# A change to a kernel

A Trainium2 kernel in raw Bass. Each change is traced through the code before it is run; then its result is given, and at the end why.

## The inputs

From the reference program:

~~~python
kernel_name = 'mk_adj_resnorm_d2_adj_r2_16d374'
_drawn_inputs = setup_inputs
def setup_inputs(seed: int=0):
    np.random.seed(seed)
    _w = jnp.asarray
    def _rec_inputs():
        import jax
        import jax.numpy as jnp
        _gk = jax.random.key(seed)
        x = -9.806e-05 + 1 * jax.random.normal(jax.random.fold_in(_gk, 1), (8192, 64), jnp.float32)
        _w = (1.0 + jnp.arange(8192, dtype=jnp.float32)) ** (-0.5)
        _w = _w / _w.mean()
        _pij = jnp.clip(0.000488281 * _w[:, None] * _w[None, :], 0.0, 1.0)
        _a = jax.random.uniform(jax.random.fold_in(_gk, 2), (8192, 8192)) < _pij
        adj = _a.astype(jnp.int32)
        return (x, adj)
    x, adj = _rec_inputs()
    def _L0_gnn_setup():
        import jax, jax.numpy as jnp
        import numpy as np
        ALPHA = 0.2
        MASK_VAL = -9000000000000000.0
        key = jax.random.key(seed)
        k1, k2, k3 = jax.random.split(key, 3)
        N, D = (4096, 64)
        h = jax.random.normal(k1, (N, D), dtype=jnp.float32)
        adj = jax.random.randint(k2, (N, N), 0, 2, dtype=jnp.int32)
        a = jax.random.normal(k3, (2 * D, 1), dtype=jnp.float32) * (1.414 / np.sqrt(D))
        return {'h': h, 'adj': adj, 'a': a}
    _L0_gnn_all = _L0_gnn_setup()
    _L0_gnn_in = {k: v for k, v in _L0_gnn_all.items() if k in ('a',)}
    del _L0_gnn_all
    def _L1_gnn_setup():
        import jax, jax.numpy as jnp
        import numpy as np
        N = 4096
        F_IN = 64
        F_OUT = 64
        NEG_SLOPE = 0.01
        MASK_FILL = -1000000000000.0
        key = jax.random.key(seed)
        k1, k2, k3, k4 = jax.random.split(key, 4)
        x = jax.random.normal(k1, (N, F_IN), dtype=jnp.float32)
        adj_matrix = jax.random.randint(k2, (N, N), 0, 2, dtype=jnp.int32)
        W = jax.random.normal(k3, (F_IN, F_OUT), dtype=jnp.float32) * (1.0 / np.sqrt(F_IN))
        a = jax.random.normal(k4, (2 * F_IN, 1), dtype=jnp.float32) * (1.0 / np.sqrt(2 * F_IN))
        return {'x': x, 'adj_matrix': adj_matrix, 'W': W, 'a': a}
    _L1_gnn_all = _L1_gnn_setup()
    _L1_gnn_in = {k: v for k, v in _L1_gnn_all.items() if k in ('W', 'a')}
    del _L1_gnn_all
    return {'x': x, 'adj': adj, 'L0_gnn_a': _L0_gnn_in['a'], 'L1_gnn_W': _L1_gnn_in['W'], 'L1_gnn_a': _L1_gnn_in['a']}
def setup_inputs(seed=0):
    import zlib
    import numpy as np
    out = dict(_drawn_inputs(seed))
    spreads = {}
    factors = {}
    for name, (base, spread) in spreads.items():
        noise = np.random.default_rng([zlib.crc32(name.encode()), seed]).standard_normal(out[name].shape)
        drawn = base * np.exp(spread * noise) if base else spread * noise
        out[name] = jnp.asarray(drawn.astype(out[name].dtype))
    for name, factor in factors.items():
        out[name] = (out[name] * factor).astype(out[name].dtype)
    return out
~~~

## The kernel

This version passes the check below.

~~~python
import numpy as np
import concourse.bass as bass
from concourse import mybir
from contextlib import ExitStack
FP32 = mybir.dt.float32
BF16 = mybir.dt.bfloat16
FP16 = mybir.dt.float16
INT16 = mybir.dt.int16
UINT16 = mybir.dt.uint16
INT32 = mybir.dt.int32
ALU = mybir.AluOpType
ACT = mybir.ActivationFunctionType
AX = mybir.AxisListType
P = 128
N = 8192
F = 64
FE = F + 1
BLOCKS = N // P
GROUPS = 8
GB = BLOCKS // GROUPS
GN = GB * P
JB = 4
BATCHES = BLOCKS // JB
UNROLL = 4
QUADS = BATCHES // UNROLL
CONSTS = 8 * 16
PARTS_PER_QUAD = GROUPS // QUADS
PARTS = 3
HALF = GB // 2
BANK = 512
HUGE = 2.0 ** 100
PLUS_BITS = 0x3C00
EPS = 1e-5
SLOPES = (0.2, 0.01)
ADJ_SLOTS, S1_SLOTS, S2_SLOTS = 4, 2, 4
SLOTS = (S1_SLOTS, S2_SLOTS)
LB = GROUPS * BATCHES
LAYER_FREES = 2 + 2 * GROUPS
SUM_AFTER = 0
ROOT_AFTER_XT = 5
ELU_AFTER, ROOT_AFTER = 6, 10
FREE = 1
FINISH_STEPS = (16, 17)
def build(nc, x_rows, x_cols, adj_t, a0_row, a0, a1, w, w_t, out):
    ctx = ExitStack()
    def sb(name, shape, dt=FP32):
        return ctx.enter_context(nc.sbuf_tensor(name, shape, dt))
    def sem(name):
        return ctx.enter_context(nc.semaphore(name))
    with ctx:
        x_sb = sb("x_sb", [P, BLOCKS, F])
        h_sb = sb("h_sb", [P, BLOCKS, FE])
        hs_sb = sb("hs_sb", [P, BLOCKS, 2, PARTS, FE], BF16)
        u_row = sb("u_row", [P, N])
        adj_sb = sb("adj_sb", [P, ADJ_SLOTS, JB, GN], BF16)
        sign_sb = sb("sign_sb", [P, S2_SLOTS, JB, GN], FP16)
        s1_sb = sb("s1_sb", [P, S1_SLOTS, JB, GN], BF16)
        s2_sb = sign_sb[:, :, :, :].bitcast(BF16)
        stage = sb("stage", [P, GB, 2, FE])
        stage_2 = sb("stage_2", [P, GB, 2, FE])
        num = stage_2[:, :, 0, :]
        tmp = stage_2[:, :, 1, :]
        xt_sb = s1_sb[:, :, :, :].rearrange("p k j i -> p (k j i)").bitcast(FP32)\
            .rearrange("p (c n) -> p c n", c=GROUPS)
        product = sign_sb[:, 2:4, :, :].rearrange("p k j i -> p (k j i)").bitcast(FP32)\
            .rearrange("p (b f) -> p b f", b=BLOCKS)
        hsum_group = sign_sb[:, 1, :, :].rearrange("p j i -> p (j i)").bitcast(FP32)[:, 0:GROUPS * FE]\
            .rearrange("p (c f) -> p c f", c=GROUPS)
        ident = sb("ident", [P, P])
        ones = sb("ones", [P, P])
        a_row = sb("a_row", [P, 2, F])
        a0_sb = sb("a0_sb", [P, 2])
        w_ext = sb("w_ext", [P, F + 2])
        a_wide = [sb("a0_wide", [P, P]), sb("a1_wide", [P, P])]
        a1_sb = sb("a1_sb", [F, 2])
        w_t_sb = sb("w_t_sb", [F, 2, F])
        uv = sb("uv", [P, BLOCKS, 2])
        v_huge = sb("v_huge", [P, BLOCKS])
        fac = sb("fac", [P, 4, BLOCKS])
        peak = sb("peak", [P, BLOCKS])
        vmax_part = sb("vmax_part", [P, 1])
        vmax_one = sb("vmax_one", [1, 1])
        vmax = sb("vmax", [P, 1])
        hsum_part = sb("hsum_part", [P, FE])
        hsum = sb("hsum", [P, FE])
        small = sb("small", [P, 6, GB])
        acc = ctx.enter_context(nc.psum_tensor("acc", [P, GB, BANK], FP32))
        consts_loaded = sem("consts_loaded")
        x_loaded = sem("x_loaded")
        xt_loaded = sem("xt_loaded")
        ident_made = sem("ident_made")
        adj_loaded = [sem(f"adj_loaded{i}") for i in range(ADJ_SLOTS)]
        w_projected = sem("w_projected")
        w_ready = sem("w_ready")
        xt_made = sem("xt_made")
        xt_copied = sem("xt_copied")
        u_made = sem("u_made")
        h_made = sem("h_made")
        v_ready = sem("v_ready")
        u_copied = sem("u_copied")
        h_copied = sem("h_copied")
        stat_in = sem("stat_in")
        stat_out = sem("stat_out")
        exp_in = sem("exp_in")
        exp_out = sem("exp_out")
        vector_step = sem("vector_step")
        parts_ready = sem("parts_ready")
        stage_filled = sem("stage_filled")
        part_made = sem("part_made")
        sign_ready = sem("sign_ready")
        adj_read = sem("adj_read")
        masks_ready = sem("masks_ready")
        masks_used = sem("masks_used")
        half_summed = sem("half_summed")
        first_copied = sem("first_copied")
        acc_free = sem("acc_free")
        mid_added = sem("mid_added")
        stage_read = sem("stage_read")
        elu_in = sem("elu_in")
        elu_out = sem("elu_out")
        norm_in = sem("norm_in")
        norm_ln = sem("norm_ln")
        norm_out = sem("norm_out")
        rows_ready = sem("rows_ready")
        out_sent = sem("out_sent")
        block = ctx.enter_context(nc.Block())
        def of_group(g):
            return bass.ds(g * GB, GB)
        sums = acc[:, :, 0:2 * PARTS * FE].rearrange("p b (s t f) -> p b s t f", s=2, t=PARTS)
        def u_banks(layer, c):
            first = 2 * (c % 4) if layer == 0 else 2 + 2 * (c % 2)
            return acc[:, first:first + 2, :]
        h_banks = acc[:, 6:8, :].rearrange("p r (m c) -> p r m c", m=HALF)
        @block.gpsimd
        def _(pool):
            pool.memset(ident[:, :], 0.0).then_inc(ident_made, 1)
            pool.wait_ge(ident_made, 1)
            pool.affine_select(out=ident[:, :], in_=ident[:, :], compare_op=ALU.not_equal, fill=1.0,
                               base=0, pattern=[[-1, P]], channel_multiplier=1).then_inc(ident_made, 1)
            def load(batch, k):
                pool.dma_start(adj_sb[:, k, :, :].rearrange("p j i -> p (j i)"),
                               adj_t[bass.ds(batch * P, P), :]).then_inc(adj_loaded[k], 16)
            pool.wait_ge(x_loaded, 16)
            pool.wait_ge(xt_loaded, 16)
            for layer in range(2):
                if layer == 0:
                    for k in range(ADJ_SLOTS):
                        load(k, k)
                with pool.Fori(1 - layer, LB // UNROLL) as q:
                    for k in range(UNROLL):
                        pool.wait_ge(adj_read, layer * LB + q * UNROLL + k + 1 - ADJ_SLOTS)
                        load(q * UNROLL + k, k)
        @block.sync
        def _(sp):
            for half in range(2):
                rows = slice(half * F, (half + 1) * F)
                sp.dma_start(a0_sb[rows, :], a0).then_inc(consts_loaded, 16)
                sp.dma_start(w_ext[rows, 0:F], w).then_inc(consts_loaded, 16)
                sp.dma_start(w_t_sb[:, half, :], w_t).then_inc(consts_loaded, 16)
            sp.dma_start(a1_sb[:, :], a1).then_inc(consts_loaded, 16)
            sp.dma_start(a_row[:, :, :].rearrange("p k f -> p (k f)"), a0_row.to_broadcast([P, 2 * F]))\
                .then_inc(consts_loaded, 16)
            sp.dma_start(x_sb[:, :, :], x_rows).then_inc(x_loaded, 16)
            with sp.Fori(0, GROUPS) as g:
                sp.wait_ge(rows_ready, FREE + GROUPS + g + 1)
                sp.dma_start(out[:, of_group(g), :], x_sb[:, of_group(g), :]).then_inc(out_sent, 16)
            sp.wait_ge(out_sent, 16 * GROUPS)
        @block.tensor
        def _(pe):
            pe.sem_inc(masks_used, S2_SLOTS)
            pe.wait_ge(consts_loaded, CONSTS)
            nc.tensor.matmul(acc[:, 7, 0:2], w_t_sb[:, :, :].rearrange("k r m -> k (r m)"), a1_sb[:, :],
                             start=True, stop=True).then_inc(w_projected, 1)
            pe.wait_ge(w_ready, 1)
            pe.wait_ge(ident_made, 2)
            def project_u(layer, c):
                for half in range(2):
                    rows = slice(half * F, (half + 1) * F)
                    ins = nc.tensor.matmul(u_banks(layer, c)[:, half, :], a_wide[layer][rows, :],
                                           xt_sb[rows, c, :], start=True, stop=True)
                ins.then_inc(u_made, 1)
            def transpose(c):
                pe.wait_ge(rows_ready, FREE + c + 1)
                for m in range(HALF):
                    ins = nc.tensor.transpose(
                        acc[:, c % 2, m * P:(m + 1) * P],
                        x_sb[:, c * GB + 2 * m:c * GB + 2 * m + 2, :].rearrange("p b f -> p (b f)"), ident[:, :])
                ins.then_inc(xt_made, 1)
            def project_h(c):
                for m in range(HALF):
                    for half in range(2):
                        rows = slice(half * F, (half + 1) * F)
                        ins = nc.tensor.matmul(h_banks[:, half, m, 0:F + 2], xt_sb[rows, c, m * P:(m + 1) * P],
                                               w_ext[rows, :], start=True, stop=True)
                ins.then_inc(h_made, 1)
            def prepare(layer):
                if layer == 0:
                    pe.wait_ge(xt_loaded, 16)
                    for c in range(GROUPS):
                        if c >= 4:
                            pe.wait_ge(u_copied, c - 3)
                        project_u(layer, c)
                else:
                    pe.wait_ge(acc_free, LAYER_FREES)
                    transpose(0)
                    transpose(1)
                    for c in range(GROUPS):
                        pe.wait_ge(xt_copied, c + 1)
                        if c >= 2:
                            pe.wait_ge(u_copied, GROUPS + c - 1)
                        project_u(layer, c)
                        if c >= 1:
                            pe.wait_ge(h_copied, 1 + c)
                        project_h(c)
                        if c + 2 < GROUPS:
                            transpose(c + 2)
                pe.wait_ge(stat_in, 2 * layer + 1)
                nc.tensor.transpose(acc[0:1, 0, 0:P], vmax_part[:, :], ident[:, :])
                nc.tensor.matmul(acc[:, 1, 0:FE], ones[:, :], hsum_part[:, :], start=True, stop=True)\
                    .then_inc(stat_out, 1)
                pe.wait_ge(stat_in, 2 * layer + 2)
                nc.tensor.matmul(acc[:, 0, P:P + 1], ones[0:1, :], vmax_one[:, :], start=True, stop=True)\
                    .then_inc(stat_out, 1)
            def quad(layer, g, q, first=False, last=False):
                for k in range(UNROLL):
                    batch = q * UNROLL + k
                    if k % 2 == 0:
                        pe.wait_ge(parts_ready, FREE + layer * GROUPS + PARTS_PER_QUAD * q + k // 2 + 1)
                    pe.wait_ge(masks_ready, layer * LB + g * BATCHES + batch + 1)
                    for b in range(GB):
                        if first and k == 0 and b % HALF == 0:
                            pe.wait_ge(acc_free, layer * LAYER_FREES + 2 * g + 1 + b // HALF)
                        for j in range(JB):
                            for s, mask in enumerate((s1_sb, s2_sb)):
                                ins = nc.tensor.matmul(
                                    acc[:, b, s * PARTS * FE:(s + 1) * PARTS * FE],
                                    mask[:, k % SLOTS[s], j, b * P:(b + 1) * P],
                                    hs_sb[:, bass.ds(batch * JB + j, 1), s, :, :].rearrange(
                                        "p o t f -> p (o t f)"),
                                    start=first and k == 0 and j == 0 and s == 0,
                                    stop=last and k == UNROLL - 1 and j == JB - 1 and s == 1,
                                    skip_group_check=True)
                        if last and k == UNROLL - 1 and b == HALF - 1:
                            ins.then_inc(half_summed, 1)
                    ins.then_inc(masks_used, 1)
            for layer in range(2):
                prepare(layer)
                with pe.Fori(0, GROUPS) as g:
                    quad(layer, g, 0, first=True)
                    with pe.Fori(1, QUADS - 1) as q:
                        quad(layer, g, q)
                    quad(layer, g, QUADS - 1, last=True)
        @block.scalar
        def _(act):
            def sign(layer, g, batch):
                k = batch % S2_SLOTS
                act.wait_ge(masks_used, layer * LB + g * BATCHES + batch + 1)
                first_target = (g + batch) * GN - batch * GN
                for j in range(JB):
                    ins = nc.scalar.activation(sign_sb[:, k, j, :], u_row[:, bass.ds(first_target, GN)], ACT.Sign,
                                               bias=v_huge[:, bass.ds(batch * JB + j, 1)])
                ins.then_inc(sign_ready, 1)
            def round_parts(layer, pair, part):
                for k, buffer in enumerate((stage, stage_2)):
                    act.wait_ge(stage_filled, 2 * PARTS * (layer * GROUPS // 2 + pair) + 2 * part + k + 1)
                    nc.scalar.copy(hs_sb[:, of_group(2 * pair + k), :, part, :], buffer[:, :, :, :])\
                        .then_inc(part_made if part < PARTS - 1 else parts_ready, 1)
            def copy_first(layer, g):
                done = layer * GROUPS + g
                act.wait_ge(stage_read, FREE + done)
                for half in range(2):
                    if half == 0:
                        act.wait_ge(half_summed, done + 1)
                    else:
                        act.wait_ge(masks_used, S2_SLOTS + layer * LB + (g + 1) * BATCHES)
                    banks = slice(half * HALF, (half + 1) * HALF)
                    nc.scalar.copy(stage[:, banks, :, :], sums[:, banks, :, 0, :]).then_inc(first_copied, 1)
            def elu_exp(g):
                act.wait_ge(elu_in, g + 1)
                nc.scalar.activation(num[:, :, 0:F], num[:, :, 0:F], ACT.Exp).then_inc(elu_out, 1)
            def norm_root(layer, g):
                done = layer * GROUPS + g
                act.wait_ge(norm_in, done + 1)
                nc.scalar.activation(small[:, 3, :], small[:, 2, :], ACT.Ln).then_inc(norm_ln, 1)
                act.wait_ge(norm_ln, done + 1)
                nc.scalar.activation(small[:, 3, :], small[:, 3, :], ACT.Exp, scale=-0.5).then_inc(norm_out, 1)
            for layer in range(2):
                if layer == 0:
                    act.dma_start(xt_sb, x_cols).then_inc(xt_loaded, 16)
                    act.wait_ge(x_loaded, 16)
                    nc.scalar.copy(h_sb[:, :, 0:F], x_sb[:, :, :]).then_inc(h_copied, 1)
                else:
                    for c in range(GROUPS):
                        act.wait_ge(xt_made, c + 1)
                        nc.scalar.copy(xt_sb[:, c, :], acc[:, c % 2, :]).then_inc(xt_copied, 1)
                        if c == ROOT_AFTER_XT:
                            norm_root(0, GROUPS - 1)
                act.wait_ge(u_copied, (layer + 1) * GROUPS)
                act.wait_ge(v_ready, layer + 1)
                sign(layer, 0, 0)
                act.wait_ge(exp_in, layer + 1)
                nc.scalar.activation(fac[:, :, :], fac[:, :, :], ACT.Exp).then_inc(exp_out, 1)
                for part in range(PARTS):
                    round_parts(layer, 0, part)
                for batch in range(BATCHES):
                    q, k = divmod(batch, UNROLL)
                    if batch > 0:
                        sign(layer, 0, batch)
                    if q < QUADS - 1 and k > 0:
                        round_parts(layer, q + 1, k - 1)
                with act.Fori(1, GROUPS) as g:
                    for batch in range(BATCHES):
                        sign(layer, g, batch)
                        if batch == SUM_AFTER + 1:
                            copy_first(layer, g - 1)
                        if batch == ELU_AFTER and layer == 1:
                            elu_exp(g - 1)
                        if batch == ROOT_AFTER:
                            norm_root(layer, g - 1)
                copy_first(layer, GROUPS - 1)
                if layer == 1:
                    elu_exp(GROUPS - 1)
                    norm_root(layer, GROUPS - 1)
        @block.vector
        def _(dve):
            count = [0]
            def link(ins, base=None):
                count[0] += 1
                ins.then_inc(vector_step, 1)
                dve.wait_ge(vector_step, count[0] if base is None else base + count[0])
            def wide(ap, n, dim=2):
                shape = [P, GB, n]
                return ap.unsqueeze(dim).to_broadcast(shape)
            tt, ts, stt = nc.vector.tensor_tensor, nc.vector.tensor_scalar, nc.vector.scalar_tensor_tensor
            for free in (stage_read, parts_ready, rows_ready):
                dve.sem_inc(free, FREE)
            nc.vector.memset(h_sb[:, :, F:FE], 1.0)
            nc.vector.memset(ones[:, :], 1.0)
            dve.wait_ge(consts_loaded, CONSTS)
            ts(a_wide[0][:, :], a0_sb[:, 0:1].to_broadcast([P, P]), HUGE, None, ALU.mult)
            dve.wait_ge(w_projected, 1)
            link(nc.vector.tensor_copy(w_ext[:, F:F + 2], acc[:, 7, 0:2]))
            ts(a_wide[1][:, :], w_ext[:, F:F + 1].to_broadcast([P, P]), HUGE, None, ALU.mult).then_inc(w_ready, 1)
            def keep_u(layer, c):
                dve.wait_ge(u_made, layer * GROUPS + c + 1)
                ts(u_row[:, c * GN:(c + 1) * GN].bitcast(INT32).rearrange("p (m r n) -> p r m n", m=HALF, r=2),
                   u_banks(layer, c).bitcast(INT32).rearrange("p r (m n) -> p r m n", m=HALF), -2, None,
                   ALU.bitwise_and).then_inc(u_copied, 1)
            def keep_h(c):
                blocks = of_group(c)
                dve.wait_ge(h_made, c + 1)
                nc.vector.tensor_copy(uv[:, blocks, :].rearrange("p (m r) c -> p r m c", r=2),
                                      h_banks[:, :, :, F:F + 2])
                nc.vector.tensor_copy(h_sb[:, blocks, 0:F].rearrange("p (m r) c -> p r m c", r=2),
                                      h_banks[:, :, :, 0:F]).then_inc(h_copied, 1)
            def sum_h(c):
                nc.vector.reduce_sum(hsum_group[:, c, :], h_sb[:, of_group(c), :].rearrange("p b f -> p f b"), AX.X)
            def multiply_a(k):
                link(tt(product, x_sb[:, :, :], a_row[:, k, :].unsqueeze(1).to_broadcast([P, BLOCKS, F]), ALU.mult))
            def prepare(layer):
                if layer == 0:
                    dve.wait_ge(x_loaded, 16)
                    multiply_a(0)
                    link(nc.vector.reduce_sum(uv[:, :, 0], product, AX.X))
                    keep_u(0, 0)
                    multiply_a(1)
                    keep_u(0, 1)
                    link(nc.vector.reduce_sum(uv[:, :, 1], product, AX.X))
                    keep_u(0, 2)
                    dve.wait_ge(h_copied, 1)
                    for c in range(GROUPS):
                        sum_h(c)
                        if c + 3 < GROUPS:
                            keep_u(0, c + 3)
                else:
                    finish = {0: scale, 1: mean_if_alone, 2: divide, 3: centre, 4: variance, 5: normalise}
                    for c in range(GROUPS):
                        if c in finish:
                            finish[c](0, GROUPS - 1, 0)
                        keep_u(1, c)
                        keep_h(c)
                        dve.wait_ge(h_copied, 1 + c + 1)
                        sum_h(c)
                link(ts(v_huge[:, :], uv[:, :, 1], HUGE, 2.0 ** -30, ALU.mult, ALU.add))
                v_bits = v_huge[:, :].bitcast(INT32)
                ts(v_bits, v_bits, 1, None, ALU.bitwise_or).then_inc(v_ready, 1)
                nc.vector.reduce_max(vmax_part[:, :], uv[:, :, 1], AX.X)
                nc.vector.reduce_sum(hsum_part[:, :], hsum_group[:, :, :].rearrange("p c f -> p f c"), AX.X)\
                    .then_inc(stat_in, 1)
                dve.wait_ge(stat_out, 2 * layer + 1)
                nc.vector.tensor_copy(hsum[:, :], acc[:, 1, 0:FE])
                nc.vector.reduce_max(vmax_one[:, :], acc[0:1, 0, 0:P], AX.X).then_inc(stat_in, 1)
                dve.wait_ge(stat_out, 2 * layer + 2)
                nc.vector.tensor_copy(vmax[:, :], acc[:, 0, P:P + 1]).then_inc(acc_free, 2)
                dve.wait_ge(acc_free, layer * LAYER_FREES + 2)
                ts(fac[:, 0, :], uv[:, :, 0], vmax[:, :], None, ALU.add)
                ts(fac[:, 1, :], uv[:, :, 0], vmax[:, :], SLOPES[layer], ALU.add, ALU.mult)
                ts(fac[:, 2, :], uv[:, :, 1], vmax[:, :], None, ALU.subtract)
                link(ts(fac[:, 3, :], uv[:, :, 1], vmax[:, :], SLOPES[layer], ALU.subtract, ALU.mult))
                link(tt(peak[:, :], fac[:, 0, :], fac[:, 1, :], ALU.max))
                tt(fac[:, 0, :], fac[:, 0, :], peak[:, :], ALU.subtract)
                tt(fac[:, 1, :], fac[:, 1, :], peak[:, :], ALU.subtract).then_inc(exp_in, 1)
                dve.wait_ge(exp_out, layer + 1)
            def multiply(layer, pair):
                for k, buffer in enumerate((stage, stage_2)):
                    blocks = of_group(2 * pair + k)
                    dve.wait_ge(parts_ready, FREE + layer * GROUPS + max(2 * pair + k - 1, 0))
                    tt(buffer[:, :, 0, :], h_sb[:, blocks, :], wide(fac[:, 2, blocks], FE), ALU.mult)
                    tt(buffer[:, :, 1, :], h_sb[:, blocks, :], wide(fac[:, 3, blocks], FE), ALU.mult)\
                        .then_inc(stage_filled, 1)
            def take_away(layer, pair, part):
                for k, buffer in enumerate((stage, stage_2)):
                    rounded = hs_sb[:, of_group(2 * pair + k), :, part, :]
                    dve.wait_ge(part_made, 2 * (PARTS - 1) * (layer * GROUPS // 2 + pair) + 2 * part + k + 1)
                    tt(buffer[:, :, :, :], buffer[:, :, :, :], rounded, ALU.subtract).then_inc(stage_filled, 1)
            def classify(layer, g, batch):
                t, k = layer * LB + g * BATCHES + batch, batch % ADJ_SLOTS
                adj = adj_sb[:, k, :, :].bitcast(INT16)
                kind = sign_sb[:, k, :, :].bitcast(INT16)
                dve.wait_ge(adj_loaded[k], 16 * (layer * LB // UNROLL + g * QUADS + batch // UNROLL + 1))
                dve.wait_ge(sign_ready, t + 1)
                tt(kind, adj, sign_sb[:, k, :, :].bitcast(UINT16), ALU.min).then_inc(adj_read, 1)
            def compare(layer, g, batch):
                t, k = layer * LB + g * BATCHES + batch, batch % S2_SLOTS
                kind = sign_sb[:, k, :, :].bitcast(INT16)
                dve.wait_ge(adj_read, t + 1)
                dve.wait_ge(masks_used, t + 1 + S2_SLOTS - S1_SLOTS)
                ts(s1_sb[:, batch % S1_SLOTS, :, :], kind, float(PLUS_BITS), None, ALU.is_equal)
                ts(s2_sb[:, k, :, :], kind, float(PLUS_BITS), None, ALU.is_gt).then_inc(masks_ready, 1)
            def add_parts(layer, g):
                for half in range(2):
                    banks = slice(half * HALF, (half + 1) * HALF)
                    dve.wait_ge(first_copied, 2 * (layer * GROUPS + g) + half + 1)
                    step = layer * GROUPS * 2 + 2 * g + half
                    tt(stage[:, banks, :, :], stage[:, banks, :, :], sums[:, banks, :, 1, :], ALU.add)\
                        .then_inc(mid_added, 1)
                    dve.wait_ge(mid_added, step + 1)
                    tt(stage[:, banks, :, :], stage[:, banks, :, :], sums[:, banks, :, 2, :], ALU.add)\
                        .then_inc(acc_free, 1)
            y, o = num[:, :, 0:F], tmp[:, :, 0:F]
            def scale(layer, g, base):
                rows = of_group(g)
                dve.wait_ge(acc_free, layer * LAYER_FREES + 2 + 2 * (g + 1))
                dve.wait_ge(rows_ready, FREE + layer * GROUPS + g)
                tt(num, stage[:, :, 0, :], wide(fac[:, 0, rows], FE), ALU.mult)
                link(tt(tmp, stage[:, :, 1, :], wide(fac[:, 1, rows], FE), ALU.mult), base)
                tt(num, num, tmp, ALU.add).then_inc(stage_read, 1)
            def mean_if_alone(layer, g, base):
                dve.wait_ge(stage_read, FREE + layer * GROUPS + g + 1)
                link(ts(small[:, 0, :], num[:, :, F], 0.0, None, ALU.is_equal), base)
                link(tt(tmp, wide(hsum[:, :], FE, 1), wide(small[:, 0, :], FE), ALU.mult), base)
                link(tt(num, num, tmp, ALU.add), base)
            def divide(layer, g, base):
                link(nc.vector.reciprocal(small[:, 1, :], num[:, :, F]), base)
                link(tt(o, num[:, :, 0:F], wide(small[:, 1, :], F), ALU.mult), base)
                if layer == 0:
                    link(stt(y, o, 0.0, x_sb[:, of_group(g), :], ALU.max, ALU.add), base)
                else:
                    ts(y, o, 0.0, None, ALU.min).then_inc(elu_in, 1)
            def elu(layer, g, base):
                if layer == 1:
                    dve.wait_ge(elu_out, g + 1)
                    link(stt(y, o, 0.0, y, ALU.max, ALU.add), base)
                    link(stt(y, y, -1.0, x_sb[:, of_group(g), :], ALU.add, ALU.add), base)
            def centre(layer, g, base):
                link(nc.vector.reduce_sum(small[:, 0, :], y, AX.X), base)
                link(ts(small[:, 1, :], small[:, 0, :], 1.0 / F, None, ALU.mult), base)
                link(tt(y, y, wide(small[:, 1, :], F), ALU.subtract), base)
            def variance(layer, g, base):
                link(tt(o, y, y, ALU.mult), base)
                link(nc.vector.reduce_sum(small[:, 0, :], o, AX.X), base)
                ts(small[:, 2, :], small[:, 0, :], 1.0 / F, EPS, ALU.mult, ALU.add).then_inc(norm_in, 1)
            def normalise(layer, g, base):
                root, t = small[:, 3, :], small[:, 4, :]
                dve.wait_ge(norm_out, layer * GROUPS + g + 1)
                link(tt(t, root, root, ALU.mult), base)
                link(tt(t, t, small[:, 2, :], ALU.mult), base)
                link(ts(t, t, -0.5, 1.5, ALU.mult, ALU.add), base)
                link(tt(small[:, 5, :], root, t, ALU.mult), base)
                tt(x_sb[:, of_group(g), :], num[:, :, 0:F], wide(small[:, 5, :], F), ALU.mult)\
                    .then_inc(rows_ready, 1)
            for layer in range(2):
                if layer == 1:
                    dve.wait_ge(masks_used, S2_SLOTS + LB)
                    dve.wait_ge(sign_ready, LB)
                prepare(layer)
                multiply(layer, 0)
                classify(layer, 0, 0)
                take_away(layer, 0, 0)
                compare(layer, 0, 0)
                take_away(layer, 0, 1)
                for batch in range(BATCHES):
                    q, k = divmod(batch, UNROLL)
                    if batch > 0:
                        classify(layer, 0, batch)
                        compare(layer, 0, batch)
                    if q < QUADS - 1 and k == 0:
                        multiply(layer, q + 1)
                    elif q < QUADS - 1 and k < PARTS:
                        take_away(layer, q + 1, k - 1)
                pieces = {1: scale, 2: mean_if_alone, 4: divide, 7: elu, 8: centre, 9: variance, 12: normalise}
                start, steps = count[0], FINISH_STEPS[layer]
                with dve.Fori(1, GROUPS) as g:
                    base = (g - 1) * steps
                    for batch in range(BATCHES):
                        classify(layer, g, batch)
                        if batch == SUM_AFTER + 1:
                            add_parts(layer, g - 1)
                        compare(layer, g, batch)
                        if batch in pieces:
                            pieces[batch](layer, g - 1, base)
                assert count[0] - start == steps
                count[0] = start + (GROUPS - 1) * steps
                add_parts(layer, GROUPS - 1)
                if layer == 1:
                    for piece in pieces.values():
                        piece(layer, GROUPS - 1, 0)
    return nc
def kernel(x, adj, L0_gnn_a, L1_gnn_W, L1_gnn_a):
    import concourse.bacc as bacc
    from concourse.bass_utils import run_bass_kernel_spmd
    x, adj, a0, w, a1 = (np.asarray(v) for v in (x, adj, L0_gnn_a, L1_gnn_W, L1_gnn_a))
    adj_t = adj.reshape(GROUPS, GN, BATCHES, JB, P).transpose(0, 2, 4, 3, 1)
    arrays = {
        "x_rows": x.reshape(BLOCKS, P, F).transpose(1, 0, 2),
        "x_cols": x.reshape(GROUPS, HALF, 2, P, F).transpose(2, 4, 0, 1, 3).reshape(2 * F, GROUPS, HALF * P),
        "adj_t": adj_t.reshape(GROUPS * BATCHES * P, JB * GN),
        "a0_row": a0.T,
        "a0": a0.reshape(2, F).T,
        "a1": a1.reshape(2, F).T,
        "w": w,
        "w_t": w.T,
    }
    arrays = {name: np.ascontiguousarray(v) for name, v in arrays.items()}
    nc = bacc.Bacc("TRN2", target_bir_lowering=False, num_devices=1)
    args = [nc.dram_tensor(name, v.shape, mybir.dt.from_np(v.dtype), kind="ExternalInput").ap()
            for name, v in arrays.items()]
    out = nc.dram_tensor("out", (P, BLOCKS, F), FP32, kind="ExternalOutput").ap()
    build(nc, *args, out)
    result = run_bass_kernel_spmd(nc, [arrays], core_ids=[0]).results[0]["out"]
    return result.transpose(1, 0, 2).reshape(N, F)
~~~

## The check

Each version is built for the chip and then run in the instruction-level simulator with its race detector on. The run must end, and the outputs must be finite and agree with the reference within bounds. A version can fail by a data race, a semaphore race, a deadlock, NaN or inf, wrong values, a read of memory that it has not written, or a refusal by the build. The simulator fills memory that was never written with NaN and refuses most reads of bytes that still belong to an earlier tile.

## Change 1, to the kernel above

~~~diff
--- before.py
+++ after.py
@@ -37,6 +37,7 @@
 LB = GROUPS * BATCHES
 LAYER_FREES = 2 + 2 * GROUPS
 SUM_AFTER = 0
+EARLY = 4
 ROOT_AFTER_XT = 5
 ELU_AFTER, ROOT_AFTER = 6, 10
 FREE = 1
@@ -50,7 +51,8 @@
     with ctx:
         x_sb = sb("x_sb", [P, BLOCKS, F])
         h_sb = sb("h_sb", [P, BLOCKS, FE])
-        hs_sb = sb("hs_sb", [P, BLOCKS, 2, PARTS, FE], BF16)
+        hs_flat = sb("hs_flat", [P, BLOCKS * 2 * PARTS * FE], BF16)
+        hs_sb = hs_flat[:, :].rearrange("p (b s t f) -> p b s t f", b=BLOCKS, s=2, t=PARTS)
         u_row = sb("u_row", [P, N])
         adj_sb = sb("adj_sb", [P, ADJ_SLOTS, JB, GN], BF16)
         sign_sb = sb("sign_sb", [P, S2_SLOTS, JB, GN], FP16)
@@ -60,12 +62,10 @@
         stage_2 = sb("stage_2", [P, GB, 2, FE])
         num = stage_2[:, :, 0, :]
         tmp = stage_2[:, :, 1, :]
-        xt_sb = s1_sb[:, :, :, :].rearrange("p k j i -> p (k j i)").bitcast(FP32)\
-            .rearrange("p (c n) -> p c n", c=GROUPS)
-        product = sign_sb[:, 2:4, :, :].rearrange("p k j i -> p (k j i)").bitcast(FP32)\
-            .rearrange("p (b f) -> p b f", b=BLOCKS)
-        hsum_group = sign_sb[:, 1, :, :].rearrange("p j i -> p (j i)").bitcast(FP32)[:, 0:GROUPS * FE]\
-            .rearrange("p (c f) -> p c f", c=GROUPS)
+        words = hs_flat[:, :].bitcast(FP32)
+        xt_sb = words[:, 0:N // 2].rearrange("p (c n) -> p c n", c=GROUPS)
+        product = words[:, N // 2:N].rearrange("p (b f) -> p b f", b=BLOCKS)
+        hsum_group = words[:, N:N + GROUPS * FE].rearrange("p (c f) -> p c f", c=GROUPS)
         ident = sb("ident", [P, P])
         ones = sb("ones", [P, P])
         a_row = sb("a_row", [P, 2, F])
@@ -97,6 +97,7 @@
         u_made = sem("u_made")
         h_made = sem("h_made")
         v_ready = sem("v_ready")
+        u_cleared = sem("u_cleared")
         u_copied = sem("u_copied")
         h_copied = sem("h_copied")
         stat_in = sem("stat_in")
@@ -252,14 +253,21 @@
                     quad(layer, g, QUADS - 1, last=True)
         @block.scalar
         def _(act):
+            def sign_block(layer, g, batch, j):
+                ins = nc.scalar.activation(
+                    sign_sb[:, batch % S2_SLOTS, j, :],
+                    u_row[:, bass.ds((g + batch) * GN - batch * GN, GN)], ACT.Sign,
+                    bias=v_huge[:, batch * JB + j:batch * JB + j + 1])
+                if j == JB - 1:
+                    ins.then_inc(sign_ready, 1)
             def sign(layer, g, batch):
-                k = batch % S2_SLOTS
                 act.wait_ge(masks_used, layer * LB + g * BATCHES + batch + 1)
-                first_target = (g + batch) * GN - batch * GN
                 for j in range(JB):
-                    ins = nc.scalar.activation(sign_sb[:, k, j, :], u_row[:, bass.ds(first_target, GN)], ACT.Sign,
-                                               bias=v_huge[:, bass.ds(batch * JB + j, 1)])
-                ins.then_inc(sign_ready, 1)
+                    sign_block(layer, g, batch, j)
+            def keep_u(layer, c):
+                act.wait_ge(u_made, layer * GROUPS + c + 1)
+                nc.scalar.copy(u_row[:, c * GN:(c + 1) * GN].rearrange("p (m r n) -> p r m n", m=HALF, r=2),
+                               u_banks(layer, c).rearrange("p r (m n) -> p r m n", m=HALF)).then_inc(u_copied, 1)
             def round_parts(layer, pair, part):
                 for k, buffer in enumerate((stage, stage_2)):
                     act.wait_ge(stage_filled, 2 * PARTS * (layer * GROUPS // 2 + pair) + 2 * part + k + 1)
@@ -290,24 +298,42 @@
                     act.wait_ge(x_loaded, 16)
                     nc.scalar.copy(h_sb[:, :, 0:F], x_sb[:, :, :]).then_inc(h_copied, 1)
                 else:
-                    for c in range(GROUPS):
-                        act.wait_ge(xt_made, c + 1)
-                        nc.scalar.copy(xt_sb[:, c, :], acc[:, c % 2, :]).then_inc(xt_copied, 1)
+                    early = [(batch, j) for batch in range(EARLY) for j in range(JB)]
+                    act.wait_ge(sign_ready, LB)
+                    for c in range(GROUPS + 1):
+                        if c < GROUPS:
+                            act.wait_ge(xt_made, c + 1)
+                            nc.scalar.copy(xt_sb[:, c, :], acc[:, c % 2, :]).then_inc(xt_copied, 1)
+                        if c >= 1:
+                            keep_u(1, c - 1)
                         if c == ROOT_AFTER_XT:
                             norm_root(0, GROUPS - 1)
-                act.wait_ge(u_copied, (layer + 1) * GROUPS)
-                act.wait_ge(v_ready, layer + 1)
-                sign(layer, 0, 0)
+                        if c == 3:
+                            act.wait_ge(v_ready, 3)
+                            act.wait_ge(u_cleared, 3)
+                            act.wait_ge(masks_used, LB + S2_SLOTS)
+                        if c >= 3:
+                            for batch, j in early[:3]:
+                                sign_block(1, 0, batch, j)
+                            early = early[3:]
+                if layer == 0:
+                    for c in range(GROUPS):
+                        keep_u(0, c)
+                        if c == 3:
+                            act.wait_ge(v_ready, 2)
+                            act.wait_ge(u_cleared, 1)
+                            sign(0, 0, 0)
                 act.wait_ge(exp_in, layer + 1)
                 nc.scalar.activation(fac[:, :, :], fac[:, :, :], ACT.Exp).then_inc(exp_out, 1)
                 for part in range(PARTS):
                     round_parts(layer, 0, part)
                 for batch in range(BATCHES):
                     q, k = divmod(batch, UNROLL)
-                    if batch > 0:
+                    if batch >= (1 if layer == 0 else EARLY):
                         sign(layer, 0, batch)
                     if q < QUADS - 1 and k > 0:
                         round_parts(layer, q + 1, k - 1)
+                act.wait_ge(u_cleared, 2 * layer + 2)
                 with act.Fori(1, GROUPS) as g:
                     for batch in range(BATCHES):
                         sign(layer, g, batch)
@@ -341,11 +367,14 @@
             dve.wait_ge(w_projected, 1)
             link(nc.vector.tensor_copy(w_ext[:, F:F + 2], acc[:, 7, 0:2]))
             ts(a_wide[1][:, :], w_ext[:, F:F + 1].to_broadcast([P, P]), HUGE, None, ALU.mult).then_inc(w_ready, 1)
-            def keep_u(layer, c):
-                dve.wait_ge(u_made, layer * GROUPS + c + 1)
-                ts(u_row[:, c * GN:(c + 1) * GN].bitcast(INT32).rearrange("p (m r n) -> p r m n", m=HALF, r=2),
-                   u_banks(layer, c).bitcast(INT32).rearrange("p r (m n) -> p r m n", m=HALF), -2, None,
-                   ALU.bitwise_and).then_inc(u_copied, 1)
+            def clear_u(layer, first, last):
+                dve.wait_ge(u_copied, layer * GROUPS + last)
+                bits = u_row[:, first * GN:last * GN].bitcast(INT32)
+                ts(bits, bits, -2, None, ALU.bitwise_and).then_inc(u_cleared, 1)
+            def lift_v(blocks):
+                link(ts(v_huge[:, blocks], uv[:, blocks, 1], HUGE, 2.0 ** -30, ALU.mult, ALU.add))
+                v_bits = v_huge[:, blocks].bitcast(INT32)
+                ts(v_bits, v_bits, 1, None, ALU.bitwise_or).then_inc(v_ready, 1)
             def keep_h(c):
                 blocks = of_group(c)
                 dve.wait_ge(h_made, c + 1)
@@ -354,39 +383,42 @@
                 nc.vector.tensor_copy(h_sb[:, blocks, 0:F].rearrange("p (m r) c -> p r m c", r=2),
                                       h_banks[:, :, :, 0:F]).then_inc(h_copied, 1)
             def sum_h(c):
-                nc.vector.reduce_sum(hsum_group[:, c, :], h_sb[:, of_group(c), :].rearrange("p b f -> p f b"), AX.X)
+                link(nc.vector.reduce_sum(hsum_group[:, c, :],
+                                          h_sb[:, of_group(c), :].rearrange("p b f -> p f b"), AX.X))
             def multiply_a(k):
                 link(tt(product, x_sb[:, :, :], a_row[:, k, :].unsqueeze(1).to_broadcast([P, BLOCKS, F]), ALU.mult))
             def prepare(layer):
                 if layer == 0:
                     dve.wait_ge(x_loaded, 16)
-                    multiply_a(0)
-                    link(nc.vector.reduce_sum(uv[:, :, 0], product, AX.X))
-                    keep_u(0, 0)
-                    multiply_a(1)
-                    keep_u(0, 1)
-                    link(nc.vector.reduce_sum(uv[:, :, 1], product, AX.X))
-                    keep_u(0, 2)
+                    for k in (1, 0):
+                        multiply_a(k)
+                        link(nc.vector.reduce_sum(uv[:, :, k], product, AX.X))
+                        if k == 1:
+                            lift_v(slice(0, 2 * GB))
+                            lift_v(slice(2 * GB, BLOCKS))
+                            clear_u(0, 0, 1)
                     dve.wait_ge(h_copied, 1)
                     for c in range(GROUPS):
                         sum_h(c)
-                        if c + 3 < GROUPS:
-                            keep_u(0, c + 3)
                 else:
                     finish = {0: scale, 1: mean_if_alone, 2: divide, 3: centre, 4: variance, 5: normalise}
                     for c in range(GROUPS):
                         if c in finish:
                             finish[c](0, GROUPS - 1, 0)
-                        keep_u(1, c)
                         keep_h(c)
                         dve.wait_ge(h_copied, 1 + c + 1)
                         sum_h(c)
-                link(ts(v_huge[:, :], uv[:, :, 1], HUGE, 2.0 ** -30, ALU.mult, ALU.add))
-                v_bits = v_huge[:, :].bitcast(INT32)
-                ts(v_bits, v_bits, 1, None, ALU.bitwise_or).then_inc(v_ready, 1)
+                        if c == 1:
+                            lift_v(slice(0, 2 * GB))
+                            clear_u(1, 0, 1)
+                        if c == 6:
+                            classify(1, 0, 0)
+                    lift_v(slice(2 * GB, BLOCKS))
                 nc.vector.reduce_max(vmax_part[:, :], uv[:, :, 1], AX.X)
                 nc.vector.reduce_sum(hsum_part[:, :], hsum_group[:, :, :].rearrange("p c f -> p f c"), AX.X)\
                     .then_inc(stat_in, 1)
+                if layer == 0:
+                    classify(0, 0, 0)
                 dve.wait_ge(stat_out, 2 * layer + 1)
                 nc.vector.tensor_copy(hsum[:, :], acc[:, 1, 0:FE])
                 nc.vector.reduce_max(vmax_one[:, :], acc[0:1, 0, 0:P], AX.X).then_inc(stat_in, 1)
@@ -485,9 +517,8 @@
                     dve.wait_ge(sign_ready, LB)
                 prepare(layer)
                 multiply(layer, 0)
-                classify(layer, 0, 0)
+                compare(layer, 0, 0)
                 take_away(layer, 0, 0)
-                compare(layer, 0, 0)
                 take_away(layer, 0, 1)
                 for batch in range(BATCHES):
                     q, k = divmod(batch, UNROLL)
@@ -498,6 +529,8 @@
                         multiply(layer, q + 1)
                     elif q < QUADS - 1 and k < PARTS:
                         take_away(layer, q + 1, k - 1)
+                    if batch == BATCHES - 3:
+                        clear_u(layer, 1, GROUPS)
                 pieces = {1: scale, 2: mean_if_alone, 4: divide, 7: elu, 8: centre, 9: variance, 12: normalise}
                 start, steps = count[0], FINISH_STEPS[layer]
                 with dve.Fori(1, GROUPS) as g:
~~~

### Trace

1. The hunks in order.
- `EARLY = 4`: four batches whose signs are made early in layer 1.
- `hs_sb` becomes a view of `hs_flat`. `xt_sb`, `product` and `hsum_group` move from `s1_sb`/`sign_sb` into `words`, the FP32 view of `hs_flat`.
- New semaphore `u_cleared`.
- Scalar: `sign_block` is split out of `sign`, and `keep_u` (PSUM banks to `u_row`, `u_copied`) moves in. The waits on `u_copied` and on `v_ready` before the first sign go.
- Scalar layer loop: layer 1 interleaves `xt_sb` copies, `keep_u`, early signs. Layer 0 runs eight `keep_u` with `sign(0, 0, 0)` after c=3. `u_cleared` is awaited before the Fori.
- Vector: `keep_u` is replaced by `clear_u`, and `lift_v` is split in two.
- Vector `prepare`: layer 0 loses its `keep_u` calls. `classify` moves inside `prepare`.
- Vector main: `compare` comes directly after `multiply`, and `clear_u(layer, 1, GROUPS)` runs at batch 13.

2. Bounds and operands of the new views. `hs_flat` has 64*2*3*65 = 24960 BF16, 12480 words. `xt_sb` takes words 0..4095, `product` 4096..8191, `hsum_group` 8192..8711. All are inside, and the buffer has its old size. Scalar reads PSUM and writes SBUF in `keep_u`, which the engine allows. In `sign_block` with g=0 the start is `(0 + batch) * GN - batch * GN` = 0, and `v_huge[:, batch * JB + j:...+1]` is a [P, 1] bias.

3. Does `round_parts` overwrite live scratch in layer 0? Pair 0 writes blocks 0..15, bytes 0..12479, inside `xt_sb`. Scalar has by then run `keep_u(0, 7)`, which waits `u_made` 8, so the last project matmul has read `xt_sb`. Pair 1 writes bytes 12480..24959, over `product`. Its `stage_filled` comes from Vector work after the reduces. `hsum_group` is read by `reduce_sum(hsum_part...)` before `exp_in`. All three close.

4. Are the parts of layer 0 still read when layer 1 writes `xt_sb`? `xt_made` follows transposes queued after `pe.wait_ge(acc_free, LAYER_FREES)`, 18, whose last increments need `masks_used` for group 7. Vector's `hsum_group` write follows `dve.wait_ge(masks_used, S2_SLOTS + LB)`. Ordered.

5. Layer 1 progress.
- Scalar c=0 copies chunk 0. At c=1 it copies chunk 1 and keeps u 0 (`u_copied` 9). At c=3 it keeps u 2, then waits `v_ready` 3 and `u_cleared` 3.
- Vector supplies those at its c=1, after `h_made` 2. `project_h(1)` needs `xt_copied` 2 and `h_copied` 2, both available earlier.
- Vector `normalise` at c=5 needs `norm_out` 8, from Scalar at c=5 after `keep_u(1, 4)`. That needs PE c=4, whose waits are `u_copied` 11 (Scalar c=3) and `h_copied` 5 (Vector c=3).
- `transpose(7)` needs the rows of that `normalise`, and is queued at PE c=5 after `project_h(5)`, which needs only `h_copied` 6 from Vector c=4. Scalar awaits `xt_made` 8 at c=7.
- PE c=7 needs `u_copied` 14, from Scalar c=6.
No cycle appears.

6. Early signs. Scalar c=3..8 gives 6*3 = 18 places for 16 blocks, so all are issued. Batch 0 completes at c=4, raising `sign_ready` to LB+1, which `classify(1, 0, 0)` at Vector c=6 needs. They read `u_row[0:1024]`, cleared by `clear_u(1, 0, 1)`, and `v_huge` blocks 0..15, lifted by `lift_v(slice(0, 16))`. Sign slots 0..3 are free by `masks_used` LB+4. Batches 4 on read blocks from 16 on, lifted before `exp_in` 2, which Scalar awaits. Closed.

7. `u_cleared` counts: layer 0 makes 1 and 2, layer 1 makes 3 and 4. Scalar waits 1, 2, 3, 4 in turn. `clear_u(layer, 1, GROUPS)` touches columns from 1024, while concurrent group 0 signs read 0..1023. The u bits stay even and the v bits odd, so the sign is never zero. Closed.

8. Layer 0 PSUM: who reads the u banks, and who writes them next? `u_banks(0, c)` starts at `2 * (c % 4)`, so c=4 lands in banks 0 and 1, c=5 in 2 and 3, c=7 in 6 and 7. PE waits `pe.wait_ge(u_copied, c - 3)`: 1 at c=4, and at most 4 at c=7. So PE knows that chunks 0..3 were read, and nothing about 4..7.

After its loop PE runs `pe.wait_ge(stat_in, 2 * layer + 1)` with value 1, then `nc.tensor.transpose(acc[0:1, 0, 0:P], ...)` and a matmul into `acc[:, 1, 0:FE]`. These overwrite banks 0 and 1, from which Scalar's `keep_u(0, 4)` reads chunk 4.

9. Does `stat_in` 1 imply `keep_u(0, 4)`? Before the change Vector ran all eight `keep_u` itself before raising `stat_in`, so the wait covered the reads. Now Vector's waits up to `stat_in` 1 in layer 0 are `consts_loaded`, `w_projected`, `x_loaded`, its own `vector_step`, `u_copied` 1 from `clear_u(0, 0, 1)`, and `h_copied` 1. `h_copied` 1 is Scalar's copy before any `keep_u`. None reaches `u_copied` 5.

Could `classify(0, 0, 0)` supply it? It stands after the `stat_in` increment and waits `sign_ready` 1. That sign stands after `keep_u(0, 3)` and before `keep_u(0, 4)`. So even the second statistic matmul, into bank 0 column 128, is not ordered after chunk 4's read.

Could PE have it by another path? `parts_ready`, raised by Scalar after all eight copies, is awaited by PE only in `quad`, after `prepare`. No path exists.

10. Is the overlap real in bytes? `keep_u(0, 4)` reads all 128 partitions and all columns of banks 0 and 1. The transpose writes partition 0, columns 0..127 of bank 0, and the ones matmul writes all partitions, columns 0..64 of bank 1. The bytes are the same. The Trainium skill's PSUM page also says that a TensorE write and another engine's access to one bank × quadrant at once is a collision and is not arbitrated. Vector's reads `acc[:, 1, 0:FE]` and `acc[0:1, 0, 0:P]` are likewise unordered with Scalar's read.

11. Timing may hide it. After `clear_u(0, 0, 1)` Vector has a 4096-element multiply, its reduce and eight sums, while Scalar has four 1024-element signs and one copy before chunk 4 is out. Values would then probably be right. That is duration, not order; no semaphore orders the pair on any schedule.

12. Layer 1 for the same hazard: its u banks are 2..5. Statistics use banks 0 and 1, last read by the `xt_sb` copies, and PE has waited `xt_copied` 8. Quads are guarded by `parts_ready`. Only layer 0 is exposed.

13. Weighing: aliasing, progress, counts and operands close. The one fault is the layer 0 statistics writing banks 0 and 1 with no wait on `u_copied` 5. Forecast: the race detector reports an unordered PSUM write by PE against Scalar's read in `keep_u(0, 4)`. The remaining doubt is whether the detector judges by order or by actual overlap in time.

Verdict before the run: it fails with a data race (chance of passing: 14 in 100).

### Result

The version failed with a data race.

~~~text
PsumBankConflict: PSUM bank conflict (core 0): PE WRITE(acc) and the earlier Activation READ(acc) both use PSUM bank 0, partitions 0-31, and nothing orders them: the earlier instruction is Activation instruction #11 and engine PE is only synchronized with Activation instructions through #6.
Prior Instruction I-2565 : ACT TensorCopy wait:S[u_made]>=5 out=[dt.float32@u_row_set+4096:[[8192, 128], [128, 2], [256, 4], [1, 128]]] in=[dt.float32@acc_set:[[4096, 128], [1, 1024]]]  update:S[u_copied]++1
Current Instruction I-231 :  PE Matmult wait:S[stat_in]>=1 out=[dt.float32@acc_set:[[4096, 1], [1, 128]]] in=[dt.float32@ident_set:[[128, 128], [1, 128]], dt.float32@vmax_part_set:[[1, 128], [1, 1]]] start_tensor_calc=True stop_tensor_calc=True is_transpose=True tile_size=(128, 32) tile_position=(0, 0) 
~~~

## Trying a fix

Steps 8 to 10 found this. The transpose awaiting `stat_in` 1 writes bank 0, last read by `keep_u(0, 4)`, the read awaiting `u_made` 5. PE is synchronized through Activation #6, but that read is #11. A `u_copied` wait on PE before the statistics supplies the order.

~~~diff
--- before.py
+++ after.py
@@ -202,4 +202,5 @@
                             pe.wait_ge(u_copied, c - 3)
                         project_u(layer, c)
+                    pe.wait_ge(u_copied, GROUPS)
                 else:
                     pe.wait_ge(acc_free, LAYER_FREES)
~~~

`u_copied` 8 orders all layer 0 `keep_u` reads before both statistic writes, and through `stat_out` before Vector's reads of banks 0 and 1. PE has already raised `u_made` 8, and Scalar's waits on `v_ready` 2 and `u_cleared` 1 need nothing later from PE, so no cycle arises. Layer 1 already awaits `xt_copied` 8. The risk left is a second fault in the moved scratch or early signs, which a recount found ordered. Chance of passing: 86 in 100.

The patched version passed the check.

The pass confirms that the wait on `u_copied` removes the reported conflict and brings no other failure or deadlock in the simulator; the patched version was not run on a chip. The fault is cured, with more order than needed: 5 covers banks 0 and 1, and `parts_ready` already guards chunks 5 to 7 before the quads. Waiting for 8 gives up the allowed overlap of the statistics with the last three copies.

## Why change 1 failed

The rule is in the message and the Trainium skill's PSUM page: a TensorE write and another engine's access to one bank × quadrant must be ordered. On a chip the missing order is real, and an overlap would raise `PSUM_COLLISION` or spoil `u_row`; whether the two would overlap there was not run.

The trace in hindsight. Steps 8 to 10 hold and decided it. Step 3 places pair 1 over `product`, but `xt_sb` runs to byte 16383, so bytes 12480 to 16383 of that pair lie in `xt_sb`; the wait on `u_made` 8 that it names for pair 0 orders these too. Step 5 leaves out `xt_copied` 5 among PE's waits at c=4, and its "only" leaves out `xt_copied` 6 and `u_copied` 12 at c=5; Scalar raises them at c=4, c=5 and c=4, so there is still no cycle. Step 1 says that the wait on `v_ready` goes, and leaves out that waits for 2 and 3 take its place. The result settles step 13's doubt: the detector judged by order. The pass of the patched version supports steps 3 to 7 and 12 in the simulator. Step 11 rests on estimated durations, not run.

To carry over. When PSUM evacuation moves from one engine to another, check every later access to those banks by an engine other than the new reader, TensorE writes above all: a semaphore raised by the old engine no longer shows by itself that the reads are done.
